# A change to a kernel

A Trainium2 kernel in raw Bass. Each change is traced through the code before it is run; then its result is given, and at the end why.

## The inputs

From the reference program:

~~~python
kernel_name = 'mk_gps_d1_gnn_r8_7e26f8'
~~~

The reference program's inputs, by name, type and shape:

~~~text
x: float32 [6250, 256]
src: int32 [206250]
dst: int32 [206250]
L0_gnn_W: float32 [256, 256]
L0_gnn_attn_l: float32 [1, 8, 32]
L0_gnn_attn_r: float32 [1, 8, 32]
L0_gnn_bias: float32 [256]
L0_mix_W_qkv: float32 [256, 768]
L0_mix_b_qkv: float32 [768]
L0_mix_W_out: float32 [256, 256]
L0_mix_b_out: float32 [256]
L0_ffn_Wr: float32 [256, 8]
L0_ffn_br: float32 [8]
L0_ffn_W1: float32 [8, 256, 512]
L0_ffn_b1: float32 [8, 512]
L0_ffn_W2: float32 [8, 512, 256]
L0_ffn_b2: float32 [8, 256]
L0_ffn_gamma: float32 [256]
L0_ffn_beta: float32 [256]
~~~

## The kernel

This version passes the check below. Parts that the changes do not touch are left out, as marked.

~~~python
import math
from contextlib import ExitStack
import concourse.bass as bass
from concourse import mybir
F32 = mybir.dt.float32
BF16 = mybir.dt.bfloat16
I32 = mybir.dt.int32
ALU = mybir.AluOpType
ACT = mybir.ActivationFunctionType
AX = mybir.AxisListType
RMAX = bass.bass_isa.ReduceOp.max
P = 128
N = 6250
C = 256
H = 8
HC = C // H
KC = C // P
NT = -(-N // P)
LAST = N - (NT - 1) * P
E = 206250
G = 2
EG = G * P
U = -(-E // EG)
STEPS = U + NT - 1
SB = 4
LAG = 2
HS = SB // 2
MB = [0, 3, 4]
TB = SB * G
NB = -(-STEPS // SB)
A1 = 8
R3 = 3
IT = NB // R3
KCH = -(-(NB * SB + SB) // P)
KS = KCH * P
UCH = -(-U // P)
UF = U // P
ROW = 448
ROWS = [4, 5, 6, 7][-(KS // ROW):]
NONE = 16384
TW = C + H
PARTS = 3
AW = 2 * H
NE = 8
F = 512
FC = F // P
TOP = 2
CAPACITY = float(math.ceil(N * 1.25 / NE))
SLOPE = 0.2
LN_EPS = 1e-5
EPS_DIV = 1e-7
EPS_NORM = 1e-12
TINY = 1e-30
SPREAD = 40.0
BIG = 1e30
FIN = 203
FT = 4
XS = 2
XG = [18, 24, 33, 42, NT]
XACT = 2
XD = 18
FG = 3
HB = [2, 3, 7, 2, 3, 7, 2, 3]
HB_BEFORE = [-1, 0, -2] + [f - 2 for f in range(3, len(HB))]
NG = NT // FG
A2_LAST = NT - 1
KV = A2_LAST + 1
B_FIRST = KV + 2
B_LAST = B_FIRST + (NT - 1) // R3
assert B_LAST * R3 + 1 < FIN and XS * (NB - 2 - FIN) == XG[0] and FT * (FIN + 1 - NB) + NT > 0
assert NB == IT * R3 + 1 and NT == FG * NG + 1 and (NT - 1) % R3 == 0 and (NT - 1) % A1 == 0 and B_LAST < IT
assert (R3 * SB) % len(MB) == 0 and KS % ROW == 0
def wait(eng, sem, count):
    if isinstance(count, int) and count <= 0:
        return
    eng.wait_ge(sem, count)
class Chain:
    def __init__(self, eng, sem, base=0):
        self.eng, self.sem, self.n = eng, sem, base
    def __call__(self, ins):
        ins.then_inc(self.sem, 1)
        self.n = self.n + 1
        self.eng.wait_ge(self.sem, self.n)
def build(nc, x, src, dst, W, attn_l, attn_r, gnn_bias, W_qkv, b_qkv, W_out, b_out,
          Wr, br, W1, b1, W2, b2, gamma, beta, out):
    h_tab = nc.dram_tensor("h_tab", [NT * P, TW], F32).ap()
    xnt_d = nc.dram_tensor("xnt_d", [NT, P, C], F32).ap()
    dst_d = nc.dram_tensor("dst_d", [KS, EG], BF16).ap()
    q2t_d = nc.dram_tensor("q2t_d", [NT, P, C], F32).ap()
    with ExitStack() as ctx:
        def sb(name, shape, dt=F32):
            return ctx.enter_context(nc.sbuf_tensor(name, shape, dt))
        def sem(name):
            return ctx.enter_context(nc.semaphore(name))
        def sems(name, n):
            return [sem(f"{name}{i}") for i in range(n)]
        bank = [ctx.enter_context(nc.psum_tensor(f"bank{i}", [P, 512], F32)) for i in range(8)]
        X = sb("X", [P, NT, C])
        acc = sb("acc", [P, NT * TW])
        WORK = R3 * TB * (TW + P + P // 2)
# ... lines 101 to 130 left out
        rstd = sb("rstd", [P, NT])
# ... lines 132 to 136 left out
        sq = sb("sq", [P, C])
# ... lines 138 to 146 left out
        route_i = sb("route_i", [1, TOP], I32)
# ... lines 148 to 151 left out
        RW = TB * TW
# ... lines 153 to 169 left out
        def view(n):
            nonlocal o
            o += n
            return work[:, o - n:o]
# ... lines 174 to 192 left out
        A_COLS = A1 * (2 * C + C + 2 * H)
        o = 0
        def early(n):
            nonlocal o
            o += n
            return acc[:, o - n:o]
# ... lines 199 to 203 left out
        w1_sb = view(TOP * KC * F).rearrange("p (e k f) -> p e k f", e=TOP, k=KC)
        w2_sb = view(TOP * FC * C).rearrange("p (e f d) -> p e f d", e=TOP, f=FC)
        b1_sb = view(TOP * FC).rearrange("p (e f) -> p e f", e=TOP)
# ... lines 207 to 217 left out
        def acc_tile(t):
            return acc[:, t * TW:(t + 1) * TW]
# ... lines 220 to 228 left out
        dve_own = sem("dve_own")
# ... lines 230 to 310 left out
        rm_summed = sem("rm_summed")
        x2_ready = sem("x2_ready")
        mean_made = sem("mean_made")
        mean_kept = sem("mean_kept")
        chosen = sem("chosen")
        logits_made = sem("logits_made")
        soft_in = sem("soft_in")
        soft_out = sem("soft_out")
        route_ready = sem("route_ready")
        w1_loaded = sem("w1_loaded")
        e_loaded = sem("e_loaded")
        wsel_made = sem("wsel_made")
        w2_scaled = sem("w2_scaled")
        b2_ready = sem("b2_ready")
        b2_made = sem("b2_made")
        x2_staged = sem("x2_staged")
        x2_turned = sem("x2_turned")
        x2t_kept = sem("x2t_kept")
        hid_made = sem("hid_made")
        hid_kept = sem("hid_kept")
        y_made = sem("y_made")
        y_added = sem("y_added")
        y_own = sem("y_own")
        y_ready = sem("y_ready")
        out_stored = sems("out_stored", 2)
        block = ctx.enter_context(nc.Block())
        xv = x[0:(NT - 1) * P, :].rearrange("(t p) c -> p t c", p=P)
        XC = (NT - 1) // 6
        NX1, NX = 2 * TOP, 2 * TOP + 2
        NWG, NW = 3, 9
        LN = [(g * A1, g * A1 + A1) for g in range(NT // A1)] + [(NT - 1, NT)]
        LN_AT = [g * A1 + 5 for g in range(NT // A1)]
        TT = 3
        T_LOW, T_COUNT, T_PAST, T_STEP, T_UNIT = 5, 9, 11, 13, 17
        T_CONVERT = 34
        T_TURN = T_CONVERT + 3
        T_WEIGHT = 20
        def phases(eng, batch):
            def three(i, side, first=False):
                for q in range(R3):
                    batch(i, q, side, first)
# ... lines 352 to 365 left out
        def first_pass(tile):
            for t in range(NT):
                tile(t, t % A1, t // A1)
        def table_chunks(t):
            n = t - T_TURN
            return range(KCH * n // TT, KCH * (n + 1) // TT) if 0 <= n < TT else ()
        def finished(b):
            n = b - FIN
            return (FT * n, NT - 2 if b == NB - 1 else FT * n + FT) if n >= 0 else (0, 0)
        def steps_of(b):
            return range(min(SB, STEPS - b * SB))
        def all_stored(eng, sems_):
            for p in range(A1):
                eng.wait_ge(sems_[p], 16 * ((NT - 1 - p) // A1 + 1))
        @block.sync
        def _(sp):
            sp.dma_start(wg[:, :, 0:C], W.rearrange("(k p) n -> p k n", p=P)).then_inc(wg_loaded, 16)
            HX = XC // 2
# ... lines 384 to 386 left out
            sp.dma_start(lastd[:, 0:UF], dst[0:UF * P, EG - 1:EG].rearrange("(c p) o -> p (c o)", p=P),
                         allow_slow_non_contiguous=True).then_inc(lastd_loaded, 16)
            sp.dma_start(lastd[0:U - UF * P, UF:UCH], dst[UF * P:U, EG - 1:EG],
                         allow_slow_non_contiguous=True).then_inc(lastd_loaded, 16)
            for c in range(1, 6):
                sp.dma_start(X[:, c * XC:(c + 1) * XC, :], xv[:, c * XC:(c + 1) * XC, :]).then_inc(x_loaded[c], 16)
            sp.wait_ge(dve_own, 1)
            sp.dma_start(X[0:LAST, NT - 1, :], x[(NT - 1) * P:N, :]).then_inc(x_loaded[6], 16)
            def tile(t, p, n):
                sp.wait_ge(xnt_kept, t + 1)
                sp.dma_start(xnt_d[t:t + 1].rearrange("o p c -> p (o c)"),
                             xnt_a[p].rearrange("p k n -> p (k n)")).then_inc(xt_stored[p], 16)
                sp.wait_ge(h_kept, t + 1)
                sp.dma_start(h_tab[t * P:(t + 1) * P, :], h_a[p][:, 0:TW]).then_inc(h_stored[p], 16)
                if t == T_CONVERT + 2:
                    sp.wait_ge(dst_kept, 1)
                    sp.dma_start(dst_d.rearrange("(c p) e -> p c e", p=P), b_dst).then_inc(dst_stored, 16)
            first_pass(tile)
            all_stored(sp, xt_stored)
            def load_dst(b, q):
                sp.dma_start(hotT[q].rearrange("p j e -> p (j e)"),
                             dst_d[bass.ds(b * SB, SB)].rearrange("s e -> (s e)").unsqueeze(0).to_broadcast([P, SB * EG])
                             ).then_inc(dst_in[q], 16)
# ... lines 410 to 415 left out
            def store_q2t(t):
                sp.wait_ge(q2t_kept, t + 1)
                sp.dma_start(q2t_d[bass.ds(t, 1)].rearrange("o p c -> p (o c)"),
                             q2t_c[:].rearrange("p k n -> p (k n)")).then_inc(q2t_stored, 16)
            def batch(i, q, side, first):
# ... lines 421 to 424 left out
                if side == "qk" and q == 0:
                    wait(sp, qk_made, i)
                    sp.dma_start(xnt_c[:].rearrange("p k n -> p (k n)"),
                                 xnt_d[bass.ds(i, 1)].rearrange("o p c -> p (o c)")).then_inc(xnt_loaded, 16)
                if side == "qk" and q == 1 and not (isinstance(i, int) and i == 0):
                    store_q2t(i - 1)
                if side == "kv" and q == 1:
                    store_q2t(NT - 1)
                if side == "mix" or (side == "mix_end" and q == 0):
# ... lines 434 to 437 left out
                    wait(sp, mix_made, t - R3 + 1)
                    sp.dma_start(mix_in[q][0], xnt_d[bass.ds(t, 1)].rearrange("o p c -> p (o c)")).then_inc(mix_loaded[q], 16)
                    sp.dma_start(mix_in[q][1], q2t_d[bass.ds(t, 1)].rearrange("o p c -> p (o c)")).then_inc(mix_loaded[q], 16)
            phases(sp, batch)
            for q in range(R3):
                sp.wait_ge(dst_in[q], 16 * (IT + 1))
            sp.wait_ge(added, STEPS)
            sp.wait_ge(hotT_ready, NB + 1)
            sp.dma_start(gb[:, 0, :], gamma.unsqueeze(0).to_broadcast([P, C])).then_inc(e_loaded, 16)
            sp.dma_start(gb[:, 1, :], beta.unsqueeze(0).to_broadcast([P, C])).then_inc(e_loaded, 16)
            sp.wait_ge(chosen, 1)
            which = [sp.value_load(route_i[0:1, 0:1], min_val=0, max_val=NE - 1)]
            sp.dma_start(w1_sb[:, 0], W1[bass.ds(which[0], 1)].rearrange("o (k p) f -> p (o k) f", p=P)).then_inc(w1_loaded, 16)
            sp.dma_start(b1_sb[:, 0, :], b1[bass.ds(which[0], 1)].rearrange("o (f p) -> p (o f)", p=P),
                         allow_slow_non_contiguous=True).then_inc(w1_loaded, 16)
            which.append(sp.value_load(route_i[0:1, 1:2], min_val=0, max_val=NE - 1))
            for e, n in enumerate(which):
                sp.dma_start(b2r[:, e, :], b2[bass.ds(n, 1)]).then_inc(e_loaded, 16)
                sp.dma_start(w2_sb[:, e], W2[bass.ds(n, 1)].rearrange("o (f p) d -> p (o f) d", p=P)).then_inc(e_loaded, 16)
            def store(g, p):
                sp.wait_ge(y_ready, g + 1)
                if isinstance(g, int) and g == NG:
                    sp.dma_start(out[g * FG * P:N, :], y[p][0:LAST, 0, :]).then_inc(out_stored[p], 16)
                    return
                sp.dma_start(out[bass.ds(g * FG * P, FG * P), :].rearrange("(t p) c -> p t c", p=P),
                             y[p][:, :, :]).then_inc(out_stored[p], 16)
            with sp.Fori(0, NG // 2) as i:
# ... lines 465 to 470 left out
        def _(pool):
# ... lines 472 to 494 left out
            def keep(t, p):
                pool.wait_ge(h_kept, t + 1)
                pl.tensor_copy(a2c[:, t * AW:(t + 1) * AW], h_a[p][:, C:C + AW]).then_inc(a_kept, 1)
            def index_rows(n):
                c, a = n // 2, n % 2
                nc.gpsimd.indirect_dma_start(
                    out=(g_src, g_dst)[a][:, c, :], out_offset=None, in_=(src, dst)[a],
                    in_offset=bass.IndirectOffsetOnAxis(ap=ucol_i[:, c:c + 1], axis=0)).then_inc(steps_gathered, 16)
# ... lines 503 to 517 left out
            def tile(t, p, n):
                keep(t, p)
                if t == T_UNIT + 1:
                    pool.wait_ge(ucol_ready, 1)
                if 0 <= t - T_UNIT - 1 < 2 * KCH:
                    index_rows(t - T_UNIT - 1)
                if 0 <= t - T_TURN < 2 * KC + 4:
                    centred(t - T_TURN)
# ... lines 526 to 546 left out
            def seg_gathers():
                with pool.Fori(0, NB * TB) as j:
                    pool.wait_ge(seg_hot, j + 1)
                    nc.gpsimd.tensor_copy(seg_i[:], srcT[:, bass.ds(j, 1)]).then_inc(seg_idx, 1)
                    pool.wait_ge(seg_idx, j + 1)
                    pool.sem_inc(seg_begun, 1)
                    nc.gpsimd.indirect_dma_start(
                        out=seg_rows, out_offset=None, in_=h_tab,
                        in_offset=bass.IndirectOffsetOnAxis(ap=seg_i[:, 0:1], axis=0)).then_inc(seg_in, 16)
                pool.wait_ge(seg_hot, NB * TB + 1)
            phases(pool, batch)
            def stage(g, p, n):
                wait(pool, x2_turned, g - 1)
                a3 = acc[:].rearrange("p (t w) -> p t w", w=TW)
                nc.gpsimd.tensor_copy(x2s[p][:, 0:n, :], a3[:, bass.ds(g * FG, n), 0:C]).then_inc(x2_staged, 1)
            pool.wait_ge(x2_ready, 2 * FG)
            stage(0, 0, FG)
# ... lines 564 to 571 left out
        def _(act):
            for a, attn_ in enumerate((attn_l, attn_r)):
                act.dma_start(attn[:, a, :], attn_.rearrange("a h j -> a (h j)").to_broadcast([P, C])).then_inc(wg_loaded, 16)
            def root(n, r):
                act.wait_ge(var_ready, n + 1)
                nc.scalar.activation(r, r, ACT.Sqrt).then_inc(root_ready, 1)
            def turned_xn(t, p, n):
                act.wait_ge(xn_turned, t + 1)
                wait(act, h_made, t - A1 + 1)
                wait(act, xt_stored[p], n * 16)
                nc.scalar.copy(xnt_a[p].rearrange("p k n -> p (k n)"), bank[p % 2][:, 0:C]).then_inc(xnt_kept, 1)
            def tile(t, p, n):
                if t + 1 < NT:
# ... lines 585 to 587 left out
                wait(act, a_kept, t - A1 + 1)
                nc.scalar.copy(h_a[p], bank[2 + p % 2][:, 0:C + 2 * H]).then_inc(h_kept, 1)
                if t in LN_AT:
                    g = LN_AT.index(t) + 1
# ... lines 592 to 603 left out
            def transposed(b, q, n):
                act.wait_ge(dst_in[q], n * 16)
                nc.scalar.activation(hotT[q], hotT[q], ACT.Square, bias=pcol[:]).then_inc(dst_squared, 1)
                act.wait_ge(dst_squared, b + 1)
                nc.scalar.activation(hotT[q], hotT[q], ACT.Relu, bias=ones[:, 0:1], scale=-1.0).then_inc(hotT_ready, 1)
            def weights(b, q):
                act.wait_ge(u_ready, b + 1)
                u = zb[:, q, 0, :].rearrange("p (j h) -> p j h", h=H)
                nc.scalar.activation(pk_ex, u, ACT.Exp).then_inc(ex_ready, 1)
                nc.scalar.activation(ring[q][:, :, C:TW], u, ACT.Exp).then_inc(den_ready, 1)
            nc.scalar.copy(acc[:, A_COLS:], small[:, 31:32].to_broadcast([P, NT * TW - A_COLS])).then_inc(acc_zero, 1)
            act.wait_ge(wvt_turned, 1)
            act.wait_ge(dst_stored, 16)
            nc.scalar.copy(wvT.rearrange("p k n -> p (k n)"), bank[5][:]).then_inc(wvt_kept, 1)
            for stored in (h_stored, xt_stored):
                all_stored(act, stored)
            act.wait_ge(a_kept, NT)
            act.wait_ge(acc_zero, 1)
            nc.scalar.copy(acc[:, 0:A_COLS], acc[:, A_COLS:2 * A_COLS]).then_inc(acc_zero, 1)
            transposed(0, 0, 1)
            transposed(1, 1, 1)
            weights(0, 0)
            def squares_sq(t):
                act.wait_ge(k2_ready, t + 1)
                nc.scalar.activation(sq[:], q2[:], ACT.Square, accum_out=nq[:, bass.ds(t, 1)]).then_inc(k2_squared, 1)
                act.wait_ge(k2_squared, t * 2 + 1)
                nc.scalar.activation(sq[:], k2[:], ACT.Square).then_inc(k2_squared, 1)
            def batch(i, q, side, first):
                b = i * R3 + q
# ... lines 633 to 656 left out
                if side == "kv2" and q == 0:
                    act.wait_ge(kx_turned, 1)
                    nc.scalar.copy(wqkv[:].rearrange("p k n -> p (k n)")[:, 0:2 * C], bank[5][:]).then_inc(kxt_kept, 1)
            def sums(t):
                act.wait_ge(x1_made, t + 1)
                nc.scalar.activation(acc_tile(t)[:, 0:C], X[:, t, :], ACT.Identity, scale=-1.0 / C,
                                     accum_out=sc[:, 3, t:t + 1]).then_inc(x1_summed, 1)
                act.wait_ge(x1_summed, 2 * t + 1)
                nc.scalar.activation(acc_tile(t)[:, 0:C], X[:, t, :], ACT.Square, bias=sc[:, 3, t:t + 1],
                                     accum_out=sc[:, 2, t:t + 1]).then_inc(x1_summed, 1)
            def keep_q2t(t):
                act.wait_ge(q2_turned, t + 1)
                wait(act, q2t_stored, 16 * t)
                nc.scalar.copy(q2t_c[:].rearrange("p k n -> p (k n)"), bank[5][:, 0:C]).then_inc(q2t_kept, 1)
            phases(act, batch)
            def normal(a, e):
                for t in range(a, e):
                    nc.scalar.activation(acc_tile(t)[:, 0:C], X[:, t, :], ACT.Identity, bias=nmr[:, t:t + 1],
                                         scale=rstd[:, t:t + 1]).then_inc(x2_ready, 1)
            x2_root = len(LN)
            root(x2_root, rstd[:, 0:XG[0]])
            for t in range(XG[0], XG[1]):
                sums(t)
            for g in range(1, len(XG)):
                root(x2_root + g, rstd[:, XG[g - 1]:XG[g]])
            nc.scalar.activation(small[0:1, 30:31], small[0:1, 31:32], ACT.Exp)
            act.wait_ge(x2_scaled, 1)
            normal(0, 2 * FG)
            act.wait_ge(mean_made, 1)
            nc.scalar.copy(sq[0:1, :], bank[5][0:1, 0:C]).then_inc(mean_kept, 1)
            act.wait_ge(mean_made, 2)
            nc.scalar.copy(mcol[:], bank[1][:, 16:16 + KC]).then_inc(mean_kept, 1)
            act.wait_ge(soft_in, 1)
            nc.scalar.activation(route[:, 2, :], route[:, 1, :], ACT.Exp).then_inc(soft_out, 1)
            act.wait_ge(soft_in, 2)
            nc.scalar.activation(route[:, 6, :], route[:, 5, :], ACT.Exp).then_inc(soft_out, 1)
            act.wait_ge(soft_in, 3)
            nc.scalar.activation(route[:, 12, 0:1], route[:, 11, 0:1], ACT.Exp).then_inc(soft_out, 1)
            act.wait_ge(chosen, 1)
            second = act.value_load(route_i[0:1, 1:2], min_val=0, max_val=NE - 1)
            act.dma_start(w1_sb[:, 1], W1[bass.ds(second, 1)].rearrange("o (k p) f -> p (o k) f", p=P)).then_inc(w1_loaded, 16)
            act.dma_start(b1_sb[:, 1, :], b1[bass.ds(second, 1)].rearrange("o (f p) -> p (o f)", p=P),
                          allow_slow_non_contiguous=True).then_inc(w1_loaded, 16)
            normal(2 * FG, XD)
            nc.scalar.activation(small[0:1, 30:31], small[0:1, 31:32], ACT.Gelu)
            def x2_out(g, p, n):
                act.wait_ge(x2_turned, g + 1)
                for k in range(KC):
                    nc.scalar.copy(x2t[p][:, k, 0:n * P], bank[k][:, 0:n * P]).then_inc(x2t_kept, 1)
            def hidden(g, p, n, roots=True):
                for f in range(TOP * FC):
                    if f == FC and roots:
                        root(g + len(LN) + len(XG) - 2, ysc[:, p, 5, :])
                    act.wait_ge(hid_made, g * (TOP * FC) + f + 1)
                    nc.scalar.activation(hT[p][:, f, 0:n * P], bank[HB[f]][:, 0:n * P], ACT.Gelu,
                                         bias=b1_sb[:, f // FC, f % FC:f % FC + 1]).then_inc(hid_kept, 1)
            x2_out(0, 0, FG)
            act.wait_ge(w1_loaded, 16 * NX1)
            hidden(0, 0, FG, False)
            x2_out(1, 1, FG)
            hidden(1, 1, FG, False)
            with act.Fori(1, NG // 2) as i:
                for p in range(2):
                    x2_out(i * 2 + p, p, FG)
                    hidden(i * 2 + p, p, FG)
            x2_out(NG, 0, 1)
            hidden(NG, 0, 1)
            root(NG + len(LN) + len(XG) - 1, ysc[:, 1, 5, :])
            root(NG + len(LN) + len(XG), ysc[:, 0, 5, 0:1])
        @block.tensor
        def _(pe):
# ... lines 728 to 731 left out
            def xn_in(t, p):
                pe.wait_ge(xn_ready, t + 1)
                wait(pe, xnt_kept, t - 1)
                for k in range(KC):
                    ins = turn(bank[p % 2][:, k * P:(k + 1) * P], xn_a[p][:, k * P:(k + 1) * P], ident[:])
                ins.then_inc(xn_turned, 1)
# ... lines 738 to 785 left out
            def pick(b, q):
                _, ts = nc.values_load_multi_w_load_instructions(
                    t_a2c[0:1, bass.ds(b * SB, SB)], engines=[mybir.EngineType.PE], min_val=0,
                    max_val=(NT - 1) * PARTS * AW, skip_runtime_bounds_check_because="steps' node tiles are clamped")
                pe.wait_ge(hotT_ready, b + 1)
                wait(pe, u_ready, b)
                for j in range(TB):
                    ins = mm(bank[2][:, j * PARTS * AW:(j + 1) * PARTS * AW], hotT[q][:, j, :],
                             a2p[:, bass.ds(ts[j // G], PARTS * AW)], start=True, stop=True)
                ins.then_inc(a2c_picked, 1)
# ... lines 796 to 799 left out
            with pe.If(wide > 0):
                with pe.Fori(0, NB * TB) as j:
# ... lines 802 to 806 left out
                    ins.then_inc(seg_spread, 1)
                pe.wait_ge(seg_spread, NB * TB)
            pe.wait_ge(t_ready, 1)
            pe.wait_ge(c_ready, 1)
            pick(0, 0)
            pe.wait_ge(wqk_ready, 1)
            def qk_part(i, k):
                if k == 0:
                    pe.wait_ge(xnt_loaded, (i + 1) * 16)
                    wait(pe, q2t_kept, i)
                    mm(bank[5][:], ones[0:1, :], bqk[:].rearrange("a k n -> a (k n)"), start=True, stop=False)
                ins = mm(bank[5][:], xnt_c[:, k, :], wqkv[:, k, 0:2 * C], start=False, stop=(k == KC - 1))
                if k == KC - 1:
                    ins.then_inc(qk_made, 1)
# ... lines 821 to 836 left out
            def mix_part(t, q, n, k):
                xt, q2t = (a.rearrange("p (k n) -> p k n", k=KC) for a in mix_in[q])
                if k == 0:
                    pe.wait_ge(mix_loaded[q], n * 32)
                    wait(pe, mix_added, t * 2)
                    mm(bank[5][:, 0:C], ones[0:1, :], rows[0:1, 2, :], start=True, stop=False)
                    for k in range(KC):
                        mm(bank[5][:, 0:C], xt[:, k, :], wvo[:, k, :], start=False, stop=(k == KC - 1))
                else:
                    for k in range(KC):
                        ins = mm(bank[6][:, 0:C], q2t[:, k, :], kvw[:, k, :], start=(k == 0), stop=(k == KC - 1))
                    ins.then_inc(mix_made, 1)
# ... lines 849 to 877 left out
            def batch(i, q, side, first):
# ... lines 879 to 882 left out
                for s in steps_of(b):
                    if s % HS == 0:
                        pe.wait_ge(msg_ready, b * 2 + s // HS + 1)
                    if s == 0:
                        pe.wait_ge(den_ready, b + 1)
                    wait(pe, added, b * SB + s + 1 - len(MB))
                    for g in range(G):
                        ins = mm(bank[MB[(q * SB + s) % len(MB)]][:, 0:TW], hot[q][:, s * G + g, :], ring[q][:, s * G + g, :],
# ... lines 891 to 893 left out
                        between(i, q, side, first, s // HS)
            phases(pe, batch)
            def x2_in(g, p, n):
                pe.wait_ge(x2_staged, g + 1)
                wait(pe, x2t_kept, g * KC)
                for k in range(KC):
                    for j in range(n):
                        ins = turn(bank[k][:, j * P:(j + 1) * P], x2s[p][:, j, k * P:(k + 1) * P], ident[:])
                ins.then_inc(x2_turned, 1)
            row = bank[5][0:1, 0:C]
            for g, e in enumerate(XG):
                pe.wait_ge(x2_scaled, g + 1)
                for t in range(XG[g - 1] if g else 0, e):
                    n = LAST if t == NT - 1 else P
                    mm(row, rstd[0:n, t:t + 1], X[0:n, t, :], start=(t == 0), stop=False, skip_group_check=True)
            pe.wait_ge(rm_summed, 1)
            for k in range(KC):
                ins = mm(row[:, k * P:(k + 1) * P], small[:, 29:30], ones[:], start=False, stop=True, skip_group_check=True)
            ins.then_inc(mean_made, 1)
            pe.wait_ge(mean_kept, 1)
            for k in range(KC):
                ins = mm(bank[1][:, 16 + k:17 + k], sq[0:1, k * P:(k + 1) * P], ones[0:1, 0:1], start=True, stop=True)
            ins.then_inc(mean_made, 1)
            pe.wait_ge(mean_kept, 2)
            for k in range(KC):
                ins = mm(bank[1][0:1, 0:NE], mcol[:, k:k + 1], wr_sb[:, k, :], start=(k == 0), stop=(k == KC - 1))
            ins.then_inc(logits_made, 1)
            pe.wait_ge(soft_in, 1)
            x2_in(0, 0, FG)
            pe.wait_ge(route_ready, 1)
            mm(bank[4][:, 0:TOP], ones[0:1, :], route[0:1, 14, 0:TOP], start=True, stop=True).then_inc(wsel_made, 1)
            def hidden(g, p, n):
                pe.wait_ge(x2t_kept, (g + 1) * KC)
                for f in range(TOP * FC):
                    before = HB_BEFORE[f]
                    wait(pe, hid_kept, g * (TOP * FC) + before)
                    for k in range(KC):
                        ins = mm(bank[HB[f]][:, 0:n * P], w1_sb[:, f // FC, k, (f % FC) * P:(f % FC + 1) * P],
                                 x2t[p][:, k, 0:n * P], start=(k == 0), stop=(k == KC - 1))
                    ins.then_inc(hid_made, 1)
            def down(g, p, n):
                pe.wait_ge(hid_kept, (g + 1) * (TOP * FC))
                for j in range(n):
                    wait(pe, y_added, g * FG + j - FG + 1)
                    for f in range(TOP * FC):
                        ins = mm(bank[4 + j][:, 0:C], hT[p][:, f, j * P:(j + 1) * P], w2_sb[:, f // FC, f % FC, :],
                                 start=(f == 0), stop=(f == TOP * FC - 1))
                    ins.then_inc(y_made, 1)
            pe.wait_ge(w1_loaded, 16 * NX1)
            hidden(0, 0, FG)
            x2_in(1, 1, FG)
            pe.wait_ge(b2_ready, 1)
            mm(bank[6][:, 0:C], ones[0:1, :], b2r[0:1, 2, :], start=True, stop=True).then_inc(b2_made, 1)
            pe.wait_ge(w2_scaled, 1)
            for g in range(2):
                hidden(g + 1, 1 - g, FG)
                x2_in(g + 2, g, FG)
                down(g, g, FG)
# ... lines 952 to 963 left out
        def _(dve):
            v = nc.vector
            own = Chain(dve, dve_own)
            def ln_var(link, st, s, m, r):
                v.tensor_tensor(s[1], st[:, :, 2], st[:, :, 5], ALU.add).then_inc(link.sem, 1)
                v.tensor_tensor(s[2], st[:, :, 1], st[:, :, 4], ALU.add).then_inc(link.sem, 1)
                link.n = link.n + 2
                link(v.tensor_tensor(s[0], st[:, :, 1], st[:, :, 4], ALU.subtract))
                link(v.scalar_tensor_tensor(out=s[0], in0=s[0], scalar=C / 4.0, in1=s[0], op0=ALU.mult, op1=ALU.mult))
                v.tensor_scalar(m, s[2], 0.5, None, ALU.mult).then_inc(link.sem, 1)
                link.n = link.n + 1
                link(v.tensor_tensor(s[1], s[1], s[0], ALU.add))
                v.tensor_scalar(r, s[1], 1.0 / C, LN_EPS, ALU.mult, ALU.add).then_inc(var_ready, 1)
            def ln_root(link, n, r):
                dve.wait_ge(root_ready, n + 1)
                link(v.reciprocal(r, r))
            def ln_stats(link, n, st, s, m, r):
                ln_var(link, st, s, m, r)
                ln_root(link, n, r)
# ... lines 983 to 985 left out
            def measure(t):
                v.bn_stats(stat[:, t, :], X[:, t, :]).then_inc(x_measured, 1)
            def ln_of(g):
                a, e = LN[g]
                return stat[:, a:e, :], [sc[:, n, a:e] for n in range(4)], mean[:, a:e], rstd[:, a:e]
# ... lines 991 to 1011 left out
            def weights_summed():
                dve.wait_ge(w_loaded, 16 * NW)
                v.tensor_reduce(small[:, 0:4].rearrange("p (k a) -> p k a", a=2),
                                wqkv[:, :, 0:2 * C].rearrange("p k (a n) -> p k a n", a=2), AX.X, ALU.add).then_inc(w_summed, 1)
                v.tensor_reduce(small[0:1, 4:6], bqk[:], AX.X, ALU.add).then_inc(w_summed, 1)
                own(v.tensor_copy(bvx, bv_col[:].unsqueeze(2).to_broadcast([P, KC, P])))
                dve.sem_inc(bvx_ready, 1)
# ... lines 1019 to 1031 left out
            def pasts():
                dve.wait_ge(tiles_counted, 1)
                own(v.tensor_tensor(first[0:NT], bank[7][0:NT, 480:481], ucol[0:NT, 0:1], ALU.add))
                v.tensor_scalar(past[0:NT, :], kio[0:NT, :], first[0:NT], None, ALU.is_ge).then_inc(past_ready, 1)
# ... lines 1036 to 1076 left out
            def convert():
                dve.wait_ge(steps_gathered, 16 * 2 * KCH)
                v.tensor_copy(f_src.rearrange("p c e -> p (c e)"), g_src.rearrange("p c e -> p (c e)")).then_inc(f_ready, 1)
                for c in range(KCH):
                    ins = v.tensor_scalar(f_dst[:, c, :], g_dst[:, c, :], tcol[:, c:c + 1], None, ALU.subtract)
                ins.then_inc(f_ready, 1)
                dve.wait_ge(f_ready, 2)
                v.tensor_copy(b_dst.rearrange("p c e -> p (c e)"), f_dst.rearrange("p c e -> p (c e)")).then_inc(dst_kept, 1)
# ... lines 1085 to 1092 left out
            def one_hots(b, q):
                wait(dve, summed, (b - R3 + 1) * SB)
                v.tensor_tensor(hot[q], iota_b.unsqueeze(1).to_broadcast([P, TB, P]),
                                dstT[:, bass.ds(b * TB, TB)].unsqueeze(2).to_broadcast([P, TB, P]),
                                ALU.is_equal).then_inc(hot_ready, 1)
# ... lines 1098 to 1161 left out
            def exponents(b, q, n):
                dve.wait_ge(gathered[q], n * 16 * TB - (SB - len(steps_of(b))) * 16 * G)
                dve.wait_ge(a2c_picked, b + 1)
                z = [zb[:, q, k, :].rearrange("p (j h) -> p j h", h=H) for k in range(3)]
                pk = bank[2][:, 0:TB * PARTS * AW].rearrange("p (j k a) -> p j a k", k=PARTS, a=AW)
                link = Chain(dve, z_own, b * 4)
                link(v.tensor_reduce(zs[:], pk, AX.X, ALU.add))
                link(v.tensor_tensor(z[0], ring[q][:, :, C:TW], zs[:, :, H:AW], ALU.add))
                link(v.scalar_tensor_tensor(out=z[1], in0=z[0], scalar=SLOPE, in1=z[0], op0=ALU.mult, op1=ALU.max))
                link(v.tensor_tensor(z[2], z[1], zs[:, :, 0:H], ALU.subtract))
                v.tensor_scalar(z[0], z[2], 0.0, None, ALU.min).then_inc(u_ready, 1)
            exponents(0, 0, 1)
            a3 = acc[:].rearrange("p (t w) -> p t w", w=TW)
            def pairs(a, e):
                return [(bank[6 + k][:, 0:min(2, e - t) * C], t, min(t + 2, e)) for k, t in enumerate(range(a, e, 2))]
            def divide(a, e):
                own(v.tensor_scalar(rden[:, 0:e - a, :], a3[:, a:e, C:TW], TINY, None, ALU.max))
                own(v.reciprocal(rden[:, 0:e - a, :], rden[:, 0:e - a, :]))
                for m, t, t_e in pairs(a, e):
                    v.tensor_tensor(m.rearrange("p (t h c) -> p t h c", t=t_e - t, h=H),
                                    a3[:, t:t_e, 0:C].rearrange("p t (h c) -> p t h c", h=H),
                                    rden[:, t - a:t_e - a, :].unsqueeze(3).to_broadcast([P, t_e - t, H, HC]),
                                    ALU.mult).then_inc(msg_scaled, t_e - t)
            def plus(a, e):
                for m, t, t_e in pairs(a, e):
                    dve.wait_ge(msg_scaled, t_e)
                    own(v.tensor_tensor(X[:, t:t_e, :], X[:, t:t_e, :], m.rearrange("p (t c) -> p t c", t=t_e - t), ALU.add))
                    dve.sem_inc(x1_made, t_e - t)
            def x2_var(g):
                a, e = ([0] + XG)[g], XG[g]
                if g < XACT:
                    dve.wait_ge(x1_summed, 2 * e)
                    v.tensor_scalar(rstd[:, a:e], sc[:, 2, a:e], 1.0 / C, LN_EPS, ALU.mult, ALU.add).then_inc(var_ready, 1)
                    return
                for t in range(a, e):
                    ins = v.bn_stats(stat[:, t, :], X[:, t, :])
                own(ins)
                ln_var(own, stat[:, a:e, :], [sc[:, k, a:e] for k in range(4)], mean[:, a:e], rstd[:, a:e])
            def x2_scale(g):
                a, e = ([0] + XG)[g], XG[g]
                ln_root(own, len(LN) + g, rstd[:, a:e])
                if g < XACT:
                    own(v.tensor_tensor(nmr[:, a:e], sc[:, 3, a:e], rstd[:, a:e], ALU.mult))
                else:
                    own(v.scalar_tensor_tensor(out=nmr[:, a:e], in0=mean[:, a:e], scalar=-1.0, in1=rstd[:, a:e],
                                               op0=ALU.mult, op1=ALU.mult))
                dve.sem_inc(x2_scaled, 1)
            def batch(i, q, side, first):
                b = i * R3 + q
                last = isinstance(i, int) and i == IT
                begin = isinstance(i, int) and i == 0 and q == 0
                before = 0 if begin else LAG
                _, ts = nc.values_load_multi_w_load_instructions(
                    t_acc[0:1, bass.ds(b * SB - before, before + SB - LAG)], engines=[mybir.EngineType.DVE], min_val=0,
                    max_val=(NT - 1) * TW, skip_runtime_bounds_check_because="steps' node tiles are clamped")
                def scale(k):
                    m = ring[q][:, k * 4:k * 4 + 4, 0:C].rearrange("p j (h c) -> p j h c", h=H)
                    ex = pk_ex[:, k * 4:k * 4 + 4, :].unsqueeze(3).to_broadcast([P, 4, H, HC])
                    v.tensor_tensor(m, m, ex, ALU.mult).then_inc(msg_ready, 1)
                def add(s):
                    n = b * SB + s
                    dve.wait_ge(summed, n + 1)
                    wait(dve, added, n)
                    a = acc[:, bass.ds(ts[s + before], TW)]
                    v.tensor_tensor(a, bank[MB[(q * SB + s) % len(MB)]][:, 0:TW], a, ALU.add).then_inc(added, 1)
                dve.wait_ge(ex_ready, b + 1)
                scale(0)
# ... lines 1229 to 1246 left out
                if not last:
                    exponents(b + 1, (q + 1) % R3, i + 1 if q < 2 else i + 2)
                if b == FIN:
                    dve.wait_ge(mix_added, 2 * NT)
                a, e = finished(b)
                if a < e:
                    dve.wait_ge(added, b * SB)
                    divide(a, min(a + FT, e))
                    if last:
                        plus(a, a + FT)
                        divide(a + FT, e)
                        plus(a + FT, e)
                add(0)
                add(1)
                if a < e and not last:
                    plus(a, e)
                if side == "mix" or (side == "mix_end" and q < 2):
                    t = (i - B_FIRST) * R3 + q - 1
                    if not (first and q == 0):
                        dve.wait_ge(mix_made, t + 1)
                        xt = X[:, bass.ds(t, 1), :]
                        v.tensor_tensor(xt, xt, bank[5][:, 0:C].unsqueeze(1), ALU.add).then_inc(mix_added, 1)
                        dve.wait_ge(mix_added, t * 2 + 1)
                        v.scalar_tensor_tensor(out=xt, in0=bank[6][:, 0:C].unsqueeze(1), scalar=nq[:, bass.ds(t, 1)],
                                               in1=xt, op0=ALU.mult, op1=ALU.add).then_inc(mix_added, 1)
                if side == "qk" and q == 1:
                    wait(dve, kx_added, i)
                    v.tensor_scalar(xn_c[:, 0:C].unsqueeze(1), X[:, bass.ds(i, 1), :], mean[:, bass.ds(i, 1)],
                                    rstd[:, bass.ds(i, 1)], ALU.subtract, ALU.mult).then_inc(xn_made, 1)
                if side == "qk" and q == 2:
                    dve.wait_ge(q2_squared, (i + 1) * 2)
# ... lines 1278 to 1289 left out
                    dve.wait_ge(roots, 2)
                    own(v.tensor_scalar(kn, kn, EPS_NORM, None, ALU.max))
                    own(v.reciprocal(small[:, 20:20 + KC], kn))
                    own(v.tensor_scalar(nq[:], nq[:], EPS_NORM, None, ALU.max))
                    own(v.reciprocal(nq[:], nq[:]))
            phases(dve, batch)
            dve.wait_ge(added, STEPS)
            divide(NT - 2, NT)
            plus(NT - 2, NT)
            x2_scale(0)
            x2_var(1)
            for g in range(XACT, len(XG)):
                x2_var(g)
                x2_scale(g - 1)
            x2_scale(len(XG) - 1)
            own(v.tensor_reduce(small[:, 29:30], nmr[:, 0:NT - 1], AX.X, ALU.add))
            own(v.tensor_tensor(small[0:LAST, 29:30], small[0:LAST, 29:30], nmr[0:LAST, NT - 1:NT], ALU.add))
            dve.sem_inc(rm_summed, 1)
            def r(n, w=NE):
                return route[0:1, n, 0:w]
            io = iota_p[0:1, 0:NE]
            dve.wait_ge(logits_made, 1)
            own(v.scalar_tensor_tensor(out=r(1), in0=bank[1][0:1, 0:NE], scalar=1.0 / N, in1=r(0), op0=ALU.mult, op1=ALU.add))
            own(v.tensor_reduce(r(3, 1), r(1), AX.X, ALU.max))
            own(v.tensor_scalar(r(1), r(1), r(3, 1), None, ALU.subtract))
# ... lines 1315 to 1351 left out
            own(v.tensor_copy(wsel[:], bank[4][:, 0:TOP]))
            dve.wait_ge(e_loaded, 16 * NX)
            own(v.tensor_scalar(b2r[:, 2, :], b2r[:, 0, :], wsel[0:1, 0:1], None, ALU.mult))
            own(v.scalar_tensor_tensor(out=b2r[:, 2, :], in0=b2r[:, 1, :], scalar=wsel[0:1, 1:2], in1=b2r[:, 2, :],
# ... lines 1356 to 1363 left out
            def finish(g, p, n):
# ... lines 1365 to 1367 left out
                for j in range(n):
                    dve.wait_ge(y_made, g * FG + j + 1)
                    v.tensor_tensor(y[p][:, j, :], bank[4 + j][:, 0:C],
                                    acc[:, bass.ds((g * FG + j) * TW, C)], ALU.add).then_inc(y_added, 1)
                dve.wait_ge(y_added, g * FG + n)
                yy = y[p][:, 0:n, :]
                def wide(a):
                    return a.unsqueeze(1).to_broadcast([P, n, C])
# ... lines 1376 to 1385 left out
                link(v.tensor_tensor(yy, yy, wide(gb[:, 1, :]), ALU.add))
                v.tensor_tensor(yy, yy, X[:, bass.ds(g * FG, n), :], ALU.add).then_inc(y_ready, 1)
            n_links = 12
            finish(0, 0, FG)
# ... lines 1390 to 1394 left out
_IN = ['x', 'src', 'dst', 'L0_gnn_W', 'L0_gnn_attn_l', 'L0_gnn_attn_r', 'L0_gnn_bias', 'L0_mix_W_qkv', 'L0_mix_b_qkv',
       'L0_mix_W_out', 'L0_mix_b_out', 'L0_ffn_Wr', 'L0_ffn_br', 'L0_ffn_W1', 'L0_ffn_b1', 'L0_ffn_W2', 'L0_ffn_b2',
       'L0_ffn_gamma', 'L0_ffn_beta']
def kernel(**inputs):
# ... lines 1399 to 1403 left out
    for name in _IN:
# ... lines 1405 to 1410 left out
        args.append(nc.dram_tensor(name, a.shape, mybir.dt.from_np(a.dtype), kind="ExternalInput").ap())
    args.append(nc.dram_tensor("out", (N, C), F32, kind="ExternalOutput").ap())
# ... lines 1413 to 1416 left out
~~~

## The check

Each version is built for the chip and then run in the instruction-level simulator with its race detector on. The run must end, and the outputs must be finite and agree with the reference within bounds. A version can fail by a data race, a semaphore race, a deadlock, NaN or inf, wrong values, a read of memory that it has not written, or a refusal by the build. The simulator fills memory that was never written with NaN and refuses most reads of bytes that still belong to an earlier tile.

## Change 1, to the kernel above

~~~diff
--- before.py
+++ after.py
@@ -56,8 +56,8 @@
 FIN = 203
 FT = 4
 XS = 2
-XG = [18, 24, 33, 42, NT]
-XACT = 2
+XG = [(0, 18), (30, 40), (18, 30), (40, NT)]
+XACT = [0, 2]
 XD = 18
 FG = 3
 HB = [2, 3, 7, 2, 3, 7, 2, 3]
@@ -67,7 +67,7 @@
 KV = A2_LAST + 1
 B_FIRST = KV + 2
 B_LAST = B_FIRST + (NT - 1) // R3
-assert B_LAST * R3 + 1 < FIN and XS * (NB - 2 - FIN) == XG[0] and FT * (FIN + 1 - NB) + NT > 0
+assert B_LAST * R3 + 1 < FIN and XS * (NB - 2 - FIN) == XG[0][1] and FT * (FIN + 1 - NB) + NT > 0
 assert NB == IT * R3 + 1 and NT == FG * NG + 1 and (NT - 1) % R3 == 0 and (NT - 1) % A1 == 0 and B_LAST < IT
 assert (R3 * SB) % len(MB) == 0 and KS % ROW == 0
 def wait(eng, sem, count):
@@ -317,7 +317,8 @@
         soft_in = sem("soft_in")
         soft_out = sem("soft_out")
         route_ready = sem("route_ready")
-        w1_loaded = sem("w1_loaded")
+        w1_loaded = sems("w1_loaded", 3)
+        b1_loaded = sem("b1_loaded")
         e_loaded = sem("e_loaded")
         wsel_made = sem("wsel_made")
         w2_scaled = sem("w2_scaled")
@@ -336,7 +337,8 @@
         block = ctx.enter_context(nc.Block())
         xv = x[0:(NT - 1) * P, :].rearrange("(t p) c -> p t c", p=P)
         XC = (NT - 1) // 6
-        NX1, NX = 2 * TOP, 2 * TOP + 2
+        NX = 2 * TOP + 2
+        FH = F // 2
         NWG, NW = 3, 9
         LN = [(g * A1, g * A1 + A1) for g in range(NT // A1)] + [(NT - 1, NT)]
         LN_AT = [g * A1 + 5 for g in range(NT // A1)]
@@ -447,10 +449,12 @@
             sp.dma_start(gb[:, 1, :], beta.unsqueeze(0).to_broadcast([P, C])).then_inc(e_loaded, 16)
             sp.wait_ge(chosen, 1)
             which = [sp.value_load(route_i[0:1, 0:1], min_val=0, max_val=NE - 1)]
-            sp.dma_start(w1_sb[:, 0], W1[bass.ds(which[0], 1)].rearrange("o (k p) f -> p (o k) f", p=P)).then_inc(w1_loaded, 16)
-            sp.dma_start(b1_sb[:, 0, :], b1[bass.ds(which[0], 1)].rearrange("o (f p) -> p (o f)", p=P),
-                         allow_slow_non_contiguous=True).then_inc(w1_loaded, 16)
+            for c in range(2):
+                sp.dma_start(w1_sb[:, 0, :, c * FH:(c + 1) * FH],
+                             W1[bass.ds(which[0], 1), :, c * FH:(c + 1) * FH].rearrange("o (k p) f -> p (o k) f", p=P)
+                             ).then_inc(w1_loaded[c], 16)
             which.append(sp.value_load(route_i[0:1, 1:2], min_val=0, max_val=NE - 1))
+            sp.dma_start(w1_sb[:, 1], W1[bass.ds(which[1], 1)].rearrange("o (k p) f -> p (o k) f", p=P)).then_inc(w1_loaded[2], 16)
             for e, n in enumerate(which):
                 sp.dma_start(b2r[:, e, :], b2[bass.ds(n, 1)]).then_inc(e_loaded, 16)
                 sp.dma_start(w2_sb[:, e], W2[bass.ds(n, 1)].rearrange("o (f p) d -> p (o f) d", p=P)).then_inc(e_loaded, 16)
@@ -674,16 +678,16 @@
                     nc.scalar.activation(acc_tile(t)[:, 0:C], X[:, t, :], ACT.Identity, bias=nmr[:, t:t + 1],
                                          scale=rstd[:, t:t + 1]).then_inc(x2_ready, 1)
             x2_root = len(LN)
-            root(x2_root, rstd[:, 0:XG[0]])
-            for t in range(XG[0], XG[1]):
+            root(x2_root, rstd[:, XG[0][0]:XG[0][1]])
+            for t in range(*XG[2]):
                 sums(t)
             for g in range(1, len(XG)):
-                root(x2_root + g, rstd[:, XG[g - 1]:XG[g]])
+                root(x2_root + g, rstd[:, XG[g][0]:XG[g][1]])
             nc.scalar.activation(small[0:1, 30:31], small[0:1, 31:32], ACT.Exp)
             act.wait_ge(x2_scaled, 1)
             normal(0, 2 * FG)
             act.wait_ge(mean_made, 1)
-            nc.scalar.copy(sq[0:1, :], bank[5][0:1, 0:C]).then_inc(mean_kept, 1)
+            nc.scalar.copy(sq[0:1, :], bank[2][0:1, 0:C]).then_inc(mean_kept, 1)
             act.wait_ge(mean_made, 2)
             nc.scalar.copy(mcol[:], bank[1][:, 16:16 + KC]).then_inc(mean_kept, 1)
             act.wait_ge(soft_in, 1)
@@ -693,10 +697,10 @@
             act.wait_ge(soft_in, 3)
             nc.scalar.activation(route[:, 12, 0:1], route[:, 11, 0:1], ACT.Exp).then_inc(soft_out, 1)
             act.wait_ge(chosen, 1)
-            second = act.value_load(route_i[0:1, 1:2], min_val=0, max_val=NE - 1)
-            act.dma_start(w1_sb[:, 1], W1[bass.ds(second, 1)].rearrange("o (k p) f -> p (o k) f", p=P)).then_inc(w1_loaded, 16)
-            act.dma_start(b1_sb[:, 1, :], b1[bass.ds(second, 1)].rearrange("o (f p) -> p (o f)", p=P),
-                          allow_slow_non_contiguous=True).then_inc(w1_loaded, 16)
+            for e in range(TOP):
+                n = act.value_load(route_i[0:1, e:e + 1], min_val=0, max_val=NE - 1)
+                act.dma_start(b1_sb[:, e, :], b1[bass.ds(n, 1)].rearrange("o (f p) -> p (o f)", p=P),
+                              allow_slow_non_contiguous=True).then_inc(b1_loaded, 16)
             normal(2 * FG, XD)
             nc.scalar.activation(small[0:1, 30:31], small[0:1, 31:32], ACT.Gelu)
             def x2_out(g, p, n):
@@ -711,7 +715,7 @@
                     nc.scalar.activation(hT[p][:, f, 0:n * P], bank[HB[f]][:, 0:n * P], ACT.Gelu,
                                          bias=b1_sb[:, f // FC, f % FC:f % FC + 1]).then_inc(hid_kept, 1)
             x2_out(0, 0, FG)
-            act.wait_ge(w1_loaded, 16 * NX1)
+            act.wait_ge(b1_loaded, 16 * TOP)
             hidden(0, 0, FG, False)
             x2_out(1, 1, FG)
             hidden(1, 1, FG, False)
@@ -900,10 +904,10 @@
                     for j in range(n):
                         ins = turn(bank[k][:, j * P:(j + 1) * P], x2s[p][:, j, k * P:(k + 1) * P], ident[:])
                 ins.then_inc(x2_turned, 1)
-            row = bank[5][0:1, 0:C]
-            for g, e in enumerate(XG):
+            row = bank[2][0:1, 0:C]
+            for g, (a, e) in enumerate(XG):
                 pe.wait_ge(x2_scaled, g + 1)
-                for t in range(XG[g - 1] if g else 0, e):
+                for t in range(a, e):
                     n = LAST if t == NT - 1 else P
                     mm(row, rstd[0:n, t:t + 1], X[0:n, t, :], start=(t == 0), stop=False, skip_group_check=True)
             pe.wait_ge(rm_summed, 1)
@@ -925,6 +929,8 @@
             def hidden(g, p, n):
                 pe.wait_ge(x2t_kept, (g + 1) * KC)
                 for f in range(TOP * FC):
+                    if isinstance(g, int) and g == 0 and f in (0, FC // 2, FC):
+                        pe.wait_ge(w1_loaded[f // (FC // 2)], 16)
                     before = HB_BEFORE[f]
                     wait(pe, hid_kept, g * (TOP * FC) + before)
                     for k in range(KC):
@@ -939,7 +945,6 @@
                         ins = mm(bank[4 + j][:, 0:C], hT[p][:, f, j * P:(j + 1) * P], w2_sb[:, f // FC, f % FC, :],
                                  start=(f == 0), stop=(f == TOP * FC - 1))
                     ins.then_inc(y_made, 1)
-            pe.wait_ge(w1_loaded, 16 * NX1)
             hidden(0, 0, FG)
             x2_in(1, 1, FG)
             pe.wait_ge(b2_ready, 1)
@@ -1188,8 +1193,8 @@
                     own(v.tensor_tensor(X[:, t:t_e, :], X[:, t:t_e, :], m.rearrange("p (t c) -> p t c", t=t_e - t), ALU.add))
                     dve.sem_inc(x1_made, t_e - t)
             def x2_var(g):
-                a, e = ([0] + XG)[g], XG[g]
-                if g < XACT:
+                a, e = XG[g]
+                if g in XACT:
                     dve.wait_ge(x1_summed, 2 * e)
                     v.tensor_scalar(rstd[:, a:e], sc[:, 2, a:e], 1.0 / C, LN_EPS, ALU.mult, ALU.add).then_inc(var_ready, 1)
                     return
@@ -1198,9 +1203,9 @@
                 own(ins)
                 ln_var(own, stat[:, a:e, :], [sc[:, k, a:e] for k in range(4)], mean[:, a:e], rstd[:, a:e])
             def x2_scale(g):
-                a, e = ([0] + XG)[g], XG[g]
+                a, e = XG[g]
                 ln_root(own, len(LN) + g, rstd[:, a:e])
-                if g < XACT:
+                if g in XACT:
                     own(v.tensor_tensor(nmr[:, a:e], sc[:, 3, a:e], rstd[:, a:e], ALU.mult))
                 else:
                     own(v.scalar_tensor_tensor(out=nmr[:, a:e], in0=mean[:, a:e], scalar=-1.0, in1=rstd[:, a:e],
@@ -1254,6 +1259,7 @@
                     divide(a, min(a + FT, e))
                     if last:
                         plus(a, a + FT)
+                        x2_scale(0)
                         divide(a + FT, e)
                         plus(a + FT, e)
                 add(0)
@@ -1296,11 +1302,10 @@
             dve.wait_ge(added, STEPS)
             divide(NT - 2, NT)
             plus(NT - 2, NT)
-            x2_scale(0)
-            x2_var(1)
-            for g in range(XACT, len(XG)):
+            for g in range(1, len(XG)):
                 x2_var(g)
-                x2_scale(g - 1)
+                if g > 1:
+                    x2_scale(g - 1)
             x2_scale(len(XG) - 1)
             own(v.tensor_reduce(small[:, 29:30], nmr[:, 0:NT - 1], AX.X, ALU.add))
             own(v.tensor_tensor(small[0:LAST, 29:30], small[0:LAST, 29:30], nmr[0:LAST, NT - 1:NT], ALU.add))
~~~

### Trace

1. The diff, hunk by hunk.
- Constants: `XG` becomes four pairs (0,18), (30,40), (18,30), (40,49). `XACT` becomes the list [0, 2].
- The assert now reads `XG[0][1]`.
- Semaphores: `w1_loaded` becomes three, and `b1_loaded` is new. `NX1` goes and `FH` = 256 comes.
- SP: W1 of expert 0 is loaded in two column halves, then W1 of expert 1. The `b1` load leaves SP.
- ACT: root slices, `sums` over `XG[2]`, the copy from bank 2, two `b1` loads, and a wait on `b1_loaded`.
- PE: `row` moves from bank 5 to bank 2. The groups run as pairs, and per-piece W1 waits replace the single one.
- DVE: `x2_var` and `x2_scale` take pairs. `x2_scale(0)` moves into the last batch, and the tail loop is rewritten.

2. Constants. NT = 49, LAST = 106, U = 806, STEPS = 854, NB = 214, IT = 71. The assert needs 2*(214-2-203) = 18, and `XG[0][1]` is 18. The groups cover 0..17, 30..39, 18..29 and 40..48, which is all 49 tiles once each.

3. Can the three W1 waits pass before their data? SP sends one DMA of 16 to each of `w1_loaded[0]`, `[1]` and `[2]`. With FC = 4, PE waits at f = 0, 2 and 4 on indices 0, 1 and 2. f = 0 and 1 read columns 0..255 of expert 0, f = 2 and 3 read 256..511, and f = 4..7 read expert 1. Each wait is for the full 16 of one DMA, which the Trainium skill's DMA page gives as the point where all data has landed. Later calls of `hidden` follow in PE order, and the loop's `g` is not an int, so it adds no wait. Source `W1[..., :, c*FH:(c+1)*FH]` gives [128, 2, 256], and the target slice is [128, 2, 256].

4. Is `w1_sb[:, 1]` free when SP writes it? SP has waited for `dst_in`, `added` = 854, `hotT_ready` and `chosen`. The old ACT issue waited only for `chosen`, besides ACT's own earlier waits. `chosen` comes after DVE's routing work, which needs `logits_made`, and so PE's row matmuls and ACT's mean copies. The old users of the work area are behind those links. The write is ordered.

5. `b1`. ACT issues two DMAs on `b1_loaded` after `chosen` and waits 16*TOP = 32 before its first `hidden`. No partial count is waited on, so mixed completions of the two DMAs cannot satisfy it early. The only printed reader of `b1_sb` is ACT's Gelu bias. Each address uses its own `value_load` of `route_i`, ordered by `chosen`.

6. ACT and DVE counts for the statistics. The earlier `sums` must bring `x1_summed` to 36 for tiles 0..17. Some of those calls lie in the omitted part of ACT's batch, but the assert still fixes 18 tiles. ACT then runs `sums(18)`, waiting 37 between its two instructions, through `sums(29)`, ending at 60. `x2_var(2)` waits for 2*30 = 60. Tiles 30 and up are not summed by ACT, and no printed wait asks for more than 60.

7. Does the out-of-order group 1 break a root? DVE's tail does var(1), var(2), scale(1), var(3), scale(2), scale(3). ACT does root 0, sums 18..29, then roots 1, 2, 3 on 30:40, 18:30 and 40:49. Root 1 needs var(1), issued before DVE waits for the sums. Root 2 needs var(2), which needs 60, and the sums precede all those roots. Root 3 needs var(3), and DVE reaches that after scale(1), which root 1 has satisfied. There is no cycle, and the slices match on both sides.

8. Scratch overlap. While ACT writes `sc[:, 3, t]`, `sc[:, 2, t]` and `acc_tile(t)` for t in 18..29, DVE's `ln_var` works on `sc[:, :, 30:40]`, `mean[:, 30:40]` and `rstd[:, 30:40]`. These are disjoint. `sums(t)` waits `x1_made` of t+1, which follows `divide` and `plus` of tile t, so the acc tile is no longer read by `divide`. For group 2, `g in XACT` makes `nmr` from `sc[:, 3]`, which ACT filled with the negated mean. Groups 1 and 3 use `mean`, filled by `ln_var`. Each takes the source that was written.

9. The moved `x2_scale(0)`. In the last batch b = 213, `finished` gives (40, 47). DVE divides and adds 40..43, runs `x2_scale(0)`, then does 44..46. `ln_root` waits for ACT's root, which waits for `x2_var(0)`. That call is not among the printed lines. The old code called `x2_scale(0)` right after `phases`, so `x2_var(0)` sits in an omitted part of the batch, either before this point (just after `scale(0)`) or in the omitted part further down. The first place is consistent with its wait of 36 on sums that end by the previous batch. The second would hang, and the printed lines do not exclude it.

10. Could ACT be blocked by work DVE does after `x2_scale(0)`? ACT's root stands after its `phases`. The printed `weights` and `transposed` need `u_ready` and `dst_in`, neither of which comes from the last batch's `add`. The rest of ACT's batch is omitted. The 18 sums need `x1_made` of at most 18, given long before. No printed cycle appears.

11. Does the earlier `x2_scaled` release anyone too soon? ACT's `normal(0, 6)` overwrites acc tiles, but stands behind roots 1..3. Root 3 needs var(3), after `added` = 854. PE's row matmuls stand behind all its step matmuls, and read `rstd[:, 0:18]` and X tiles 0..17 while DVE writes X tiles 44..48. These are disjoint. The `sem_inc` follows `own`'s wait on the `nmr` write, so the values have landed.

12. Is bank 2 free for `row`? Its last printed use is `pick`, read by DVE's `tensor_reduce` in `exponents(213)`, run in batch 212 and waited through the z chain. That precedes `x2_scaled`. During the row matmuls DVE touches banks 6 and 7 in `divide` and `plus`, and banks 0 and 3 in `add`. ACT touches none in its printed code. No two engines meet in one bank and quadrant, which is the collision condition in the Trainium skill's PSUM page.

13. Accumulation and reuse of bank 2. The first matmul is t = 0 of group (0,18), with `start=True`. It covers all 256 columns, and all later ones have start False. No other matmul enters bank 2 before the closing pair, so a cleared bit cannot lose a sum. ACT's copy follows `mean_made` 1, and PE waits `mean_kept` 1 before anything else. `hidden(0)` at f = 0 writes bank 2 with no `hid_kept` wait, but it is behind that wait. The transposes use banks 0 and 1.

14. Indices with `len(XG)`, now 4. The first looped root in `hidden(2)` is 2 + len(LN) + 4 - 2 = len(LN) + 4. The statistics use len(LN) + 0..3, so the next `var_ready` belongs to `finish(0)`. The DVE side of that index is in omitted lines. The constant's length is the natural source there, but this is not seen.

15. Weighing. The riskiest new access is the row accumulation in bank 2 released by the early `x2_scaled`. It closes by `pe.wait_ge(x2_scaled, g + 1)` standing after PE's own steps, and by `pe.wait_ge(mean_kept, 1)` before reuse. The remaining doubt is the unseen place of `x2_var(0)` and any unseen ACT wait in the last batch, which would give a hang. Everything printed is consistent, so a pass is forecast.

Verdict before the run: it passes the check (chance of passing: 87 in 100).

### Result

The version passed the check. It also gave the right result on a Trainium2 chip.

## Why change 1 passed

A near version failed with a data race:

~~~text
PsumBankConflict: PSUM bank conflict (core 0): DVE WRITE(bank5) and the earlier PE WRITE(bank5) both use PSUM bank 5, partitions 0-31, and nothing orders them: the earlier instruction is PE instruction #4373 and engine DVE is only synchronized with PE instructions through #4360.
Prior Instruction I-23219 :  PE Matmult out=[dt.float32@bank5_set:[[512, 1], [1, 256]]] in=[dt.float32@X_set+2048:[[12544, 128], [1, 256]], dt.float32@rstd_set+8:[[49, 128], [1, 1]]] start_tensor_calc=False stop_tensor_calc=False tile_size=(128, 32) tile_position=(0, 0) 
[cut]
~~~

From that version to this one:

~~~diff
--- before.py
+++ after.py
@@ -688,5 +688,5 @@
             normal(0, 2 * FG)
             act.wait_ge(mean_made, 1)
-            nc.scalar.copy(sq[0:1, :], bank[5][0:1, 0:C]).then_inc(mean_kept, 1)
+            nc.scalar.copy(sq[0:1, :], bank[2][0:1, 0:C]).then_inc(mean_kept, 1)
             act.wait_ge(mean_made, 2)
             nc.scalar.copy(mcol[:], bank[1][:, 16:16 + KC]).then_inc(mean_kept, 1)
@@ -905,5 +905,5 @@
                         ins = turn(bank[k][:, j * P:(j + 1) * P], x2s[p][:, j, k * P:(k + 1) * P], ident[:])
                 ins.then_inc(x2_turned, 1)
-            row = bank[5][0:1, 0:C]
+            row = bank[2][0:1, 0:C]
             for g, (a, e) in enumerate(XG):
                 pe.wait_ge(x2_scaled, g + 1)
~~~

The most fragile point is the early release of the row sum. In the last batch `x2_scale(0)` now runs between `plus(a, a + FT)` and `divide(a + FT, e)`, so PE may start `mm(row, ...)` while DVE still has work ahead.

The near version differs only in `row = bank[5][0:1, 0:C]` and ACT's matching copy. Its message pairs a later DVE write in bank 5 with PE #4373, while DVE is synchronized with PE only through #4360. Offsets `X_set+2048` and `rstd_set+8` belong to one tile, 8 if they count elements as the pattern's steps do and 2 if they count bytes, so #4373 is in either case a matmul of the released group 0..17. The part of the message shown does not name the DVE instruction, and no printed DVE line in that stretch names bank 5: `divide` uses 6 and 7 and also writes `rden`, whose definition is left out. The writer is `divide`, by its writes of `rden`; only the definition that puts `rden` in bank 5 stands in left-out lines.

Bank 2 is safe. Its printed DVE reader, `link(v.tensor_reduce(zs[:], pk, AX.X, ALU.add))` of `exponents(213)`, ends in batch 212, ahead of the release, and `pe.wait_ge(mean_kept, 1)` guards reuse.

Before the change, `x2_scale(0)` followed `plus(NT - 2, NT)`, so DVE's earlier writes preceded `x2_scaled`. The deciding rule comes from the message, and the Trainium skill's PSUM page agrees: two engines must be ordered by bank and quadrant, not by address.

The trace in hindsight. Step 12 decided it, with step 11 for the early release: bank 2's last printed reader finishes before `x2_scaled`, and none of DVE's printed writes after it uses bank 2. Step 9 is wrong in a detail: the old `x2_scale(0)` did not come right after `phases` but after the wait on `added`, `divide(NT - 2, NT)` and `plus(NT - 2, NT)`; its conclusion about `x2_var(0)` stands. Step 12 never asked why bank 5 had to be left, and its list of DVE banks rests on printed lines only: the near version's message shows that DVE also writes bank 5, so the list is incomplete. The pass settles the doubts of steps 9 and 10: the unseen `x2_var(0)` and ACT's unseen waits in the last batch cause no hang. It also settles the `finish(0)` index left open in step 14, since the roots are matched and the values right.

To carry over. When a semaphore increment is moved earlier so that PE can start an accumulation, list every PSUM bank the signalling engine still touches after the new place with nothing that orders the touch against the accumulation, and keep the accumulation's bank off that list.
